# A change to a kernel

A Trainium2 kernel in raw Bass. Each change is traced through the code before it is run; then its result is given, and at the end why.

## The inputs

The reference program's inputs, by name, type and shape:

~~~text
L0_attn_encodings: float32 [1, 4096, 256]
L0_attn_attn_W: float32 [256, 768]
L0_attn_attn_b: float32 [768]
L0_attn_out_W: float32 [256, 256]
L0_attn_out_b: float32 [256]
L0_ffn_gate_w: float32 [256, 64]
L0_ffn_shared_gate_w: float32 [256, 1]
L0_ffn_shared_gate_up_w: float32 [256, 1024]
L0_ffn_shared_down_w: float32 [512, 256]
L0_ffn_expert_gate_up_w: float32 [64, 256, 256]
L0_ffn_expert_down_w: float32 [64, 128, 256]
L0_c: float32 [1, 256]
L0_wmod: float32 [256, 1536]
L1_attn_W_qkv: float32 [16, 256, 48]
L1_attn_W_out: float32 [16, 16, 256]
L1_ffn_gate_w: float32 [12, 256]
L1_ffn_expert_bias: float32 [12]
L1_ffn_w1: float32 [8, 512, 256]
L1_ffn_w2: float32 [8, 256, 512]
L1_c: float32 [1, 256]
L1_wmod: float32 [256, 1536]
~~~

## The kernel

This version passes the check below. Parts that the changes do not touch are left out, as marked.

~~~python
import concourse.bass as bass
import numpy as np
from concourse import mybir
from contextlib import ExitStack
F32 = mybir.dt.float32
BF16 = mybir.dt.bfloat16
I32 = mybir.dt.int32
U32 = mybir.dt.uint32
ALU = mybir.AluOpType
ACT = mybir.ActivationFunctionType
AX = mybir.AxisListType
P = 128
T = 4096
D = 256
KD = D // P
NT = T // P
CH = 512
NC = T // CH
TPC = CH // P
H = 16
HS = D // H
EPS = 1e-5
MASKED = -1e30
PARTS = 3
PAIRS = [(0, 0), (1, 0), (2, 0), (0, 1), (1, 1), (0, 2)]
SR = len(PAIRS) * HS
# ... lines 27 to 33 stand in the diff
IS = 512
ROW0 = D + E0
E1, EZ, F1 = 8, 4, 512
ET = E1 + EZ
class Env:
    pass
def new_sem(nc, e, name):
    e.sems.append(e.layer.enter_context(nc.semaphore(name)))
    return e.sems[-1]
def recycle_semaphores(nc, e):
    with nc.Block() as block:
        @block.sync
        def _(sp):
            for s in e.sems:
                sp.sem_clear(s)
    e.layer.close()
    e.sems = []
def settle(eng):
    eng.nop(nofuse=True)
def flat(ap):
    return ap.rearrange("p o d -> p (o d)")
def setup(nc, e, a):
    with ExitStack() as ctx:
        def sb(name, shape, dt=F32):
            return ctx.enter_context(nc.sbuf_tensor(name, shape, dt))
        def sem(name):
            return new_sem(nc, e, name)
# ... lines 61 to 68 left out
        rows = ctx.enter_context(nc.psum_tensor("rows", [P, 10, D], F32))
# ... lines 70 to 73 left out
        step = sem("setup_step")
        NS = 11
        with nc.Block() as block:
            @block.sync
            def _(sp):
# ... lines 79 to 91 left out
                for c in range(NC):
                    sp.dma_start(e.X[:, c * TPC:(c + 1) * TPC, :], xv[c]).then_inc(x_loaded, 16)
                sp.wait_ge(x_loaded, 16 * NC)
            @block.gpsimd
            def _(pool):
# ... lines 97 to 101 left out
                nc.gpsimd.memset(e.sum4[:, :], 0.0).then_inc(pool_step, 1)
# ... lines 103 to 109 left out
                for g in range(4):
                    pool.wait_ge(pool_step, 6 + g)
                    nc.gpsimd.affine_select(out=e.sum4[:, :], in_=e.sum4[:, :], compare_op=ALU.not_equal, fill=1.0,
                                            base=-VC * g, pattern=[[-1, VC]], channel_multiplier=1).then_inc(pool_step, 1)
                pool.wait_ge(const_made, 3)
                pool.wait_ge(pool_step, 10)
                nc.gpsimd.tensor_copy(e.ident_b[:, :], e.ident[:, :]).then_inc(const_made, 1)
# ... lines 117 to 121 left out
            def _(dve):
                n = [0]
                def link(ins):
                    n[0] += 1
                    ins.then_inc(step, 1)
                    dve.wait_ge(step, n[0])
                dve.wait_ge(silu_done, 1)
                dve.wait_ge(pool_step, 5)
                for l in range(2):
                    for k in range(KD):
                        nc.vector.tensor_scalar(c_rep[:, l, k, :], e.ones[:, :], c_silu[:, l, k:k + 1], None, ALU.mult).then_inc(rep_done, 1)
                dve.wait_ge(mod_done, 1)
                nc.vector.tensor_scalar(e.bias_qk[:, 0:KD], e.bias_qk[:, 0:KD], HS ** -0.5, None, ALU.mult)
# ... lines 135 to 139 left out
                nc.vector.tensor_copy(e.row_sb0[:, :], rows[:, 2, :])
                nc.vector.tensor_scalar(e.row_cb0[:, :], rows[:, 3, :], 1.0, None, ALU.add)
                nc.vector.tensor_copy(e.row_sb1[:, :], rows[:, 6, :])
                nc.vector.tensor_scalar(e.row_cb1[:, :], rows[:, 7, :], 1.0, None, ALU.add)
                for src, dst in ((0, e.row_ga0), (1, e.row_gb0), (4, e.row_ga1), (5, e.row_gb1)):
                    link(nc.vector.tensor_scalar(guard[:, 1, :], rows[:, src, :], 0.0, 2.0, ALU.is_ge, ALU.mult))
                    link(nc.vector.tensor_scalar(guard[:, 1, :], guard[:, 1, :], 1.0, None, ALU.subtract))
                    link(nc.vector.tensor_tensor(guard[:, 0, :], guard[:, 1, :], rows[:, src, :], ALU.mult))
                    link(nc.vector.tensor_scalar(guard[:, 0, :], guard[:, 0, :], 0.25, None, ALU.max))
                    link(nc.vector.tensor_tensor(dst[:, :], guard[:, 0, :], guard[:, 1, :], ALU.mult))
                link(nc.vector.tensor_tensor(e.row_ga1[:, :], e.row_ga1[:, :], rows[:, 8, :], ALU.mult))
                for k in range(KD):
                    nc.vector.tensor_tensor(e.w_out0[:, k, :], w_out0_raw[:, k, :], e.row_ga0[:, :], ALU.mult)
                link(nc.vector.tensor_tensor(e.b_out0[:, :], b_out0_raw[:, :], e.row_ga0[0:1, :], ALU.mult))
            @block.tensor
            def _(pe):
# ... lines 156 to 165 left out
                for j, (l, w) in enumerate(((0, 2), (0, 5), (0, 3), (0, 4), (1, 2), (1, 5), (1, 3), (1, 4))):
                    for k in range(KD):
                        nc.tensor.matmul(rows[:, j, :], c_rep[:, l, k, :], wmod[:, l, k, w * D:(w + 1) * D],
                                         start=(k == 0), stop=(k == KD - 1))
                for k in range(KD):
                    last = nc.tensor.matmul(rows[:, 8, :], e.ones[:, :], w_out1[:, k, :], start=(k == 0), stop=(k == KD - 1))
                last.then_inc(mod_done, 1)
def norm_stats(nc, e, dve, tag, step, stats_ready, root_done, src):
    n = 0
    for t in range(NT):
        nc.vector.bn_stats(e.bn6[:, t, :], src(t)).then_inc(step, 1)
    n += NT
    dve.wait_ge(step, n)
    for t in range(NT):
        nc.vector.bn_aggr(e.mv[:, t, :], e.bn6[:, t, :]).then_inc(step, 1)
    n += NT
    dve.wait_ge(step, n)
    nc.vector.tensor_scalar(e.var[:, :], e.mv[:, :, 1], EPS, None, ALU.add).then_inc(stats_ready, 1)
    dve.wait_ge(root_done, 1)
    nc.vector.reciprocal(e.rstd[:, :], e.root[:, :]).then_inc(step, 1)
    dve.wait_ge(step, n + 1)
    nc.vector.tensor_tensor(e.newt[:, :], e.rstd[:, :], e.rstd[:, :], ALU.mult).then_inc(step, 1)
    dve.wait_ge(step, n + 2)
    nc.vector.tensor_tensor(e.newt[:, :], e.newt[:, :], e.var[:, :], ALU.mult).then_inc(step, 1)
    dve.wait_ge(step, n + 3)
    nc.vector.tensor_scalar(e.newt[:, :], e.newt[:, :], -0.5, 1.5, ALU.mult, ALU.add).then_inc(step, 1)
    dve.wait_ge(step, n + 4)
    nc.vector.tensor_tensor(e.rstd[:, :], e.rstd[:, :], e.newt[:, :], ALU.mult).then_inc(step, 1)
    dve.wait_ge(step, n + 5)
    return n + 5
def project(nc, e, l, w_qkv, bias_v):
    with ExitStack() as ctx:
        def sb(name, shape, dt=F32):
            return ctx.enter_context(nc.sbuf_tensor(f"{name}{l}", shape, dt))
        def ps(name, shape):
            return ctx.enter_context(nc.psum_tensor(f"{name}{l}", shape, F32))
# ... lines 202 to 209 left out
        part = sb("part", [P, 2, PARTS, CH], BF16)
# ... lines 211 to 213 left out
        w_loaded, step, stats_ready, root_done = sem("w_loaded"), sem("step"), sem("stats"), sem("root")
# ... lines 215 to 221 left out
        with nc.Block() as block:
            @block.sync
            def _(sp):
                sp.dma_start(w[:, :, :, :], w_qkv.rearrange("(k p) s n -> p s k n", p=P)).then_inc(w_loaded, 16)
                if bias_v is not None:
                    sp.dma_start(bv[:, :], bias_v.to_broadcast([P, D])).then_inc(w_loaded, 16)
                def body(i):
                    for u in range(2):
                        for m in range(M):
# ... lines 231 to 235 left out
                            sp.dma_start(dst[:, g * P:(g + 1) * P, bass.ds(i * 2 * CH + u * CH, CH)].rearrange("s r t -> r s t"),
# ... lines 237 to 242 left out
            def _(dve):
                if bias_v is None:
                    nc.vector.memset(bv[:, :], 0.0).then_inc(step, 1)
                    dve.wait_ge(step, 1)
                norm_stats(nc, e, dve, l, sem("norm_step"), stats_ready, root_done, lambda t: e.X[:, t, :])
                if bias_v is not None:
                    dve.wait_ge(w_loaded, 32)
                def normalise(i, u):
                    for t in range(TPC):
                        tile = i * 2 * TPC + u * TPC + t
                        nc.vector.tensor_scalar(xn[:, u, t, :], flat(e.X[:, bass.ds(tile, 1), :]),
                                                e.mv[:, bass.ds(tile, 1), 0], e.rstd[:, bass.ds(tile, 1)],
                                                ALU.subtract, ALU.mult).then_inc(xn_ready, 1)
                def rests(i, u, m):
                    dve.wait_ge(first_ready, i * 2 * M + u * M + m + 1)
                    nc.vector.tensor_tensor(rest[:, m % 2, :], t32[:, m % 2, :], part[:, m % 2, 0, :], ALU.subtract).then_inc(rest_ready, 1)
                with dve.Fori(0, NC // 2, 1) as i:
                    for u in range(2):
                        normalise(i, u)
                        for m in range(M):
                            rests(i, u, m)
                        for q in range(TPC // 2):
                            dve.wait_ge(v_ready, i * 2 * 2 + u * 2 + q + 1)
                            for r in range(2):
                                tile = i * 2 * TPC + u * TPC + q * 2 + r
                                nc.vector.tensor_tensor(
                                    e.V[:, :, bass.ds(tile, 1), :].rearrange("p h o c -> p h (o c)"),
# ... lines 270 to 272 left out
            def _(act):
                act.wait_ge(stats_ready, 1)
                nc.scalar.activation(e.root[:, :], e.var[:, :], ACT.Sqrt).then_inc(root_done, 1)
                with act.Fori(0, NC // 2, 1) as i:
                    for u in range(2):
# ... lines 278 to 281 left out
                        for m in range(M):
                            n = i * 2 * M + u * M + m
                            act.wait_ge(qk_ready, n + 1)
                            scale = HS ** -0.5 if m < KD else 1.0
# ... lines 286 to 288 left out
                            else:
                                nc.scalar.activation(t32[:, m % 2, :], qk[:, m % 2, :], ACT.Copy, scale=scale).then_inc(t32_ready, 1)
                            act.wait_ge(t32_ready, n + 1)
                            act.wait_ge(stored[m % 2], (i * M + u * (M // 2) + m // 2) * 16)
                            nc.scalar.activation(part[:, m % 2, 0, :], t32[:, m % 2, :], ACT.Copy).then_inc(first_ready, 1)
                            act.wait_ge(rest_ready, n + 1)
                            nc.scalar.activation(part[:, m % 2, 1, :], rest[:, m % 2, :], ACT.Copy).then_inc(second_ready, 1)
            @block.gpsimd
            def _(pool):
                with pool.Fori(0, NC // 2, 1) as i:
                    for u in range(2):
                        for m in range(M):
                            pool.wait_ge(second_ready, i * 2 * M + u * M + m + 1)
                            nc.gpsimd.tensor_tensor(part[:, m % 2, 2, :], rest[:, m % 2, :], part[:, m % 2, 1, :],
                                                    ALU.subtract).then_inc(third_ready, 1)
            @block.tensor
            def _(pe):
                pe.wait_ge(w_loaded, 16 if bias_v is None else 32)
                with pe.Fori(0, NC // 2, 1) as i:
                    for u in range(2):
                        for k in range(KD):
                            pe.wait_ge(xn_ready, i * 2 * TPC + (u + 1) * TPC)
                            pe.wait_ge(hT_ready, i * 2 * KD + u * KD)
                            for t in range(TPC):
                                last = nc.tensor.transpose(tp[:, k, t * P:(t + 1) * P], xn[:, u, t, k * P:(k + 1) * P], e.ident[:, :])
                            last.then_inc(tp_ready, 1)
                        pe.wait_ge(hT_ready, i * 2 * KD + (u + 1) * KD)
                        for m in range(M):
# ... lines 317 to 320 left out
                            for k in range(KD):
                                last = nc.tensor.matmul(qk[:, m % 2, :], w[:, m // KD, k, (m % KD) * P:(m % KD + 1) * P],
                                                        hT[:, u, k, :], start=(k == 0), stop=(k == KD - 1))
                            last.then_inc(qk_ready, 1)
                        for q in range(TPC // 2):
                            pe.wait_ge(v_taken, i * 2 * TPC + u * TPC)
                            for r in range(2):
                                t = q * 2 + r
                                for k in range(KD):
                                    last = nc.tensor.matmul(vp[:, q, r, :], hT[:, u, k, t * P:(t + 1) * P], w[:, 2, k, :],
                                                            start=(k == 0), stop=(k == KD - 1))
                            last.then_inc(v_ready, 1)
def chunk_plan():
    plan = []
    for h in range(2):
        for j in reversed(range(NC)):
            for u in range(j + 1):
                plan.append((h, j, u, u == 0, u == j))
    return plan
def attention(nc, e, l):
    plan = chunk_plan()
    with ExitStack() as ctx:
        def sb(name, shape, dt=F32):
            return ctx.enter_context(nc.sbuf_tensor(f"{name}_a{l}", shape, dt))
        def ps(name, shape):
            return ctx.enter_context(nc.psum_tensor(f"{name}_a{l}", shape, F32))
        def sem(name):
            return new_sem(nc, e, f"at{l}_{name}")
        q_stack = [sb(f"q_stack{p}", [P, T], BF16) for p in range(2)]
        k_stack = [sb(f"k_stack{p}", [P, T], BF16) for p in range(2)]
# ... lines 351 to 365 stand in the diff
        top_ready, top_taken = sem("top_ready"), sem("top_taken")
        neg_ready, neg_rows_ready, neg_rows_set = sem("neg_ready"), sem("neg_rows_ready"), sem("neg_rows_set")
        out_ready, out_taken = sem("out_ready"), sem("out_taken")
        recip_done, step = sem("recip_done"), sem("step")
        LOADS = 2 * len(PAIRS) * 16
        ITERS = H // 2
        CHUNKS = 2 * NC
        def chunks_before(n):
            return (n // SLOTS) * CHUNKS + sum(1 for x in plan[:n % SLOTS] if x[4])
# ... lines 375 to 381 stand in the diff
                def load(p, head):
                    for n, (a, b) in enumerate(PAIRS):
                        sp.dma_start(q_stack[p][n * HS:(n + 1) * HS, :], e.q_heads[a, bass.ds(head, 1), :, :].rearrange("o r t -> (o r) t")
                                     ).then_inc(loaded[p], 16)
                        sp.dma_start(k_stack[p][n * HS:(n + 1) * HS, :], e.k_heads[b, bass.ds(head, 1), :, :].rearrange("o r t -> (o r) t")
                                     ).then_inc(loaded[p], 16)
                load(0, 0)
                load(1, 1)
                with sp.Fori(0, ITERS - 1, 1) as i:
                    for p in range(2):
                        sp.wait_ge(scores_ready, i * 2 * SLOTS + 2 * (HEAD2 * (p + 1)))
                        load(p, i * 2 + 2 + p)
                sp.wait_ge(scores_ready, (ITERS - 1) * 2 * SLOTS + 2 * HEAD2)
                load(0, 0)
                sp.wait_ge(loaded[0], LOADS * (ITERS + 1))
            @block.gpsimd
            def _(pool):
                for p in range(2):
                    nc.gpsimd.memset(k_stack[p][SR:P, :], 1.0).then_inc(ones_set, 1)
                pool.wait_ge(ones_set, 2)
                nc.gpsimd.memset(v_head[:, :, :, HS:VC], 0.0).then_inc(ones_set, 1)
                pool.wait_ge(ones_set, 3)
                nc.gpsimd.memset(v_head[:, :, :, HS:HS + 1], 1.0).then_inc(ones_set, 1)
                def stage(p, head):
                    nc.gpsimd.tensor_copy(v_head[:, p, :, 0:HS], e.V[:, bass.ds(head, 1), :, :].rearrange("p o t c -> p (o t) c")
                                          ).then_inc(v_staged, 1)
# ... lines 408 to 410 left out
                with pool.Fori(0, ITERS - 1, 1) as i:
                    for p in range(2):
                        pool.wait_ge(pv_done, i * SLOTS + HEAD2 * (p + 1))
                        stage(p, i * 2 + 2 + p)
            @block.tensor
            def _(pe):
                def main_scores(i, n, half):
                    h, j, u, first, last = plan[n % SLOTS]
                    if n > 0:
                        pe.wait_ge(exp_done, i * 2 * SLOTS + 2 * n + half - 1)
                    if half == 0 and first:
                        pe.wait_ge(neg_rows_set, i * CHUNKS + chunks_before(n) + 1)
                    for b in range(2):
                        kb = 2 * half + b
                        diag = u == j
                        c0 = P * kb if diag and j else 0
                        last_mm = nc.tensor.matmul(scores[:, half, b, c0:CH],
                                                   k_stack[h][0:MR, u * CH + kb * P:u * CH + (kb + 1) * P],
                                                   q_stack[h][0:MR, j * CH + c0:(j + 1) * CH], start=True, stop=not diag)
                        if diag:
                            m0 = P * kb if j else 0
                            last_mm = nc.tensor.matmul(scores[:, half, b, m0:P * (kb + 1)], e.ident_b[:, :],
                                                       e.mask_q[:, CH - (P * kb - m0):CH + P], start=False, stop=True)
                    last_mm.then_inc(scores_ready, 1)
                def top_scores(i, n, t):
                    h, j, u, first, last = plan[n % SLOTS]
                    m = 4 * n + t
                    if m >= 2:
                        pe.wait_ge(top_taken, i * TPC * SLOTS + m - 1)
                    if t == 0 and j == NC - 1 and first:
                        pe.wait_ge(loaded[h], i * LOADS + (n // SLOTS + 1) * LOADS)
                    diag = u == j
                    width = P * (t + 1) if diag else CH
                    last_mm = nc.tensor.matmul(tops[:, m % 2, 0:width], q_stack[h][0:SR, j * CH + t * P:j * CH + (t + 1) * P],
                                               k_stack[h][0:SR, u * CH:u * CH + width], start=True, stop=not diag)
# ... lines 446 to 469 stand in the diff
                    pe.wait_ge(exp_done, i * 2 * SLOTS + 2 * n + 2)
                    if first:
                        pe.wait_ge(acc_saved, i * CHUNKS + chunks_before(n))
                        if j == NC - 1:
                            pe.wait_ge(v_staged, i * 2 + h + 1)
                    for kb in range(TPC):
                        c0 = P * kb if u == j and j else 0
                        last_mm = nc.tensor.matmul(acc[VC * kb:VC * (kb + 1), c0:CH], v_head[:, h, u * TPC + kb, :],
                                                   prob[:, n % RING, kb, c0:CH], start=first, stop=last, skip_group_check=True)
                    last_mm.then_inc(pv_done, 1)
                pe.wait_ge(ones_set, 4)
                pe.wait_ge(loaded[1], LOADS)
                for n in range(LOOK):
# ... lines 483 to 489 stand in the diff
                    for n in range(SLOTS):
                        ahead = n + LOOK
                        main_scores(i, n + 1, 0)
                        top_scores(i, ahead, 0)
# ... lines 494 to 513 stand in the diff
                    c0 = 2 * P if u == j and j and half else 0
                    nc.scalar.activation(prob[:, n % RING, 2 * half:2 * half + 2, c0:CH], scores[:, half, :, c0:CH], ACT.Exp
                                         ).then_inc(exp_done, 1)
                def save(i, n):
                    act.wait_ge(pv_done, i * SLOTS + n + 1)
                    if chunks_before(n):
                        act.wait_ge(out_ready, i * CHUNKS + chunks_before(n))
                    nc.scalar.activation(acc_sb[:, :], acc[:, :], ACT.Copy).then_inc(acc_saved, 1)
                for n in range(LOOK):
                    if plan[n][4]:
                        neg_rows_out(0, chunks_before(n))
                with act.Fori(0, ITERS, 1) as i:
                    for n in range(SLOTS):
                        if n >= RING:
# ... lines 528 to 583 stand in the diff
            return new_sem(nc, e, f"po_{name}")
        o_in = ctx.enter_context(nc.sbuf_tensor("o_in", [P, 2, TPC, D], F32))
        oT = ctx.enter_context(nc.sbuf_tensor("oT", [P, 2, KD, CH], F32))
        tp = ctx.enter_context(nc.psum_tensor("po_tp", [P, KD, CH], F32))
        y = ctx.enter_context(nc.psum_tensor("po_y", [P, 2, TPC, D], F32))
        staged, turned, oT_ready, y_ready, added = sem("staged"), sem("turned"), sem("oT"), sem("y"), sem("added")
        with nc.Block() as block:
            @block.gpsimd
            def _(pool):
                with pool.Fori(0, NC // 2, 1) as i:
                    for u in range(2):
                        pool.wait_ge(turned, i * 2)
                        nc.gpsimd.tensor_copy(o_in[:, u, :, :], e.O[:, bass.ds(i * 2 * TPC + u * TPC, TPC), :]).then_inc(staged, 1)
            @block.tensor
            def _(pe):
                with pe.Fori(0, NC // 2, 1) as i:
                    for u in range(2):
                        pe.wait_ge(staged, i * 2 + u + 1)
                        pe.wait_ge(oT_ready, (i * 2 + u) * KD)
                        for k in range(KD):
                            for t in range(TPC):
                                last = nc.tensor.transpose(tp[:, k, t * P:(t + 1) * P], o_in[:, u, t, k * P:(k + 1) * P], e.ident[:, :])
                        last.then_inc(turned, 1)
                        pe.wait_ge(oT_ready, (i * 2 + u + 1) * KD)
                        pe.wait_ge(added, i * 2)
                        for t in range(TPC):
                            for k in range(KD):
                                nc.tensor.matmul(y[:, u, t, :], oT[:, u, k, t * P:(t + 1) * P], e.w_out0[:, k, :], start=(k == 0), stop=False)
                            last = nc.tensor.matmul(y[:, u, t, :], e.ones[0:1, :], e.b_out0[:, :], start=False, stop=True)
                        last.then_inc(y_ready, 1)
            @block.scalar
            def _(act):
                with act.Fori(0, NC // 2, 1) as i:
                    for u in range(2):
                        act.wait_ge(turned, i * 2 + u + 1)
                        for k in range(KD):
                            nc.scalar.activation(oT[:, u, k, :], tp[:, k, :], ACT.Copy).then_inc(oT_ready, 1)
            @block.vector
            def _(dve):
                with dve.Fori(0, NC // 2, 1) as i:
                    for u in range(2):
                        dve.wait_ge(y_ready, i * 2 + u + 1)
                        x = e.X[:, bass.ds(i * 2 * TPC + u * TPC, TPC), :]
                        nc.vector.tensor_tensor(x, y[:, u, :, :], x, ALU.add).then_inc(added, 1)
def feed_norm(nc, e, l, gate_w, gate_bias, outs):
    with ExitStack() as ctx:
        def sb(name, shape, dt=F32):
            return ctx.enter_context(nc.sbuf_tensor(f"fn{l}_{name}", shape, dt))
        def ps(name, shape):
            return ctx.enter_context(nc.psum_tensor(f"fn{l}_{name}", shape, F32))
        def sem(name):
            return new_sem(nc, e, f"fn{l}_{name}")
        G = outs
# ... lines 637 to 650 left out
        ld, step, stats_ready, root_done = sem("ld"), sem("step"), sem("stats"), sem("root")
        xn_ready, turned, hT_ready, rows_ready, lg_ready, lg_taken = sem("xn"), sem("turned"), sem("hT"), sem("rows"), sem("lg"), sem("lg_taken")
# ... lines 653 to 656 left out
        NL = 1 if gate_bias is None else 2
        with nc.Block() as block:
            @block.sync
            def _(sp):
                sp.dma_start(gw[:, :, :], gate_w.rearrange("(k p) n -> p k n", p=P)).then_inc(ld, 16)
                if gate_bias is not None:
                    sp.dma_start(gb[:, :], gate_bias).then_inc(ld, 16)
                if l == 0:
                    table = e.table.rearrange("(c t p) w -> c p t w", t=TPC, p=P)
                    with sp.Fori(0, NC // 2, 1) as i:
                        for u in range(2):
                            sp.wait_ge(rows_ready, i * 2 + u + 1)
                            sp.dma_start(table[bass.ds(i * 2 + u, 1), :, :, 0:D].rearrange("o p t w -> (o p) t w"), row_h[:, u, :, :]).then_inc(stored, 16)
                    sp.wait_ge(stored, 16 * NC)
            @block.vector
            def _(dve):
                norm_stats(nc, e, dve, l, sem("norm_step"), stats_ready, root_done, lambda t: e.X[:, t, :])
                if l == 0:
                    dve.wait_ge(rank_ready, 1)
                    nc.vector.tensor_copy(rank[:, :], rank_i[:, :]).then_inc(step, 1)
                    dve.wait_ge(step, 1)
                STEPS = 2
                with dve.Fori(0, NC // 2, 1) as i:
                    for u in range(2):
                        dve.wait_ge(rows_ready, i * 2)
                        dve.wait_ge(turned, i * 2)
                        for t in range(TPC):
                            tile = i * 2 * TPC + u * TPC + t
                            nc.vector.tensor_scalar(xn[:, u, t, :], flat(e.X[:, bass.ds(tile, 1), :]), e.mv[:, bass.ds(tile, 1), 0],
                                                    e.rstd[:, bass.ds(tile, 1)], ALU.subtract, ALU.mult).then_inc(xn_ready, 1)
                        dve.wait_ge(lg_ready, i * 2 + u + 1)
                        logits = e.logits[:, bass.ds(i * 2 * TPC + u * TPC, TPC), :]
                        nc.vector.tensor_copy(logits, lg[:, :, 0:G]).then_inc(lg_taken, 1)
                        if l == 0:
# ... lines 691 to 698 left out
                            nc.vector.tensor_tensor(e.chosen[:, bass.ds(i * 2 * TPC + u * TPC, TPC), :], lg[:, :, 0:E0], left[:, :, :], ALU.not_equal).then_inc(scaled, 1)
                            dve.wait_ge(scaled, i * 2 + u + 1)
                            dve.wait_ge(sel_turned, i * 2)
                            nc.vector.tensor_tensor(sel[:, u, :, :], e.chosen[:, bass.ds(i * 2 * TPC + u * TPC, TPC), :],
                                                    rank[:, bass.ds(i * 2 * TPC + u * TPC, TPC)].rearrange("p (t o) -> p t o", o=1).to_broadcast([P, TPC, E0]),
                                                    ALU.mult).then_inc(sel_ready, 1)
            @block.gpsimd
            def _(pool):
                if l == 0:
                    nc.gpsimd.iota(rank_i[:, :], [[-P, NT]], base=T, channel_multiplier=-1).then_inc(rank_ready, 1)
                with pool.Fori(0, NC // 2, 1) as i:
                    for u in range(2):
# ... lines 711 to 714 left out
                        else:
                            dst = e.H[:, bass.ds(i * 2 * TPC + u * TPC, TPC), :]
                        wide = lambda row: row[:, :].rearrange("p (o d) -> p o d", o=1).to_broadcast([P, TPC, D])
                        nc.gpsimd.tensor_tensor(dst, xn[:, u, :, :], wide(row_c), ALU.mult).then_inc(copied, 1)
# ... lines 719 to 722 left out
            def _(act):
                act.wait_ge(stats_ready, 1)
                nc.scalar.activation(e.root[:, :], e.var[:, :], ACT.Sqrt).then_inc(root_done, 1)
                with act.Fori(0, NC // 2, 1) as i:
                    for u in range(2):
                        act.wait_ge(turned, i * 2 + u + 1)
                        act.wait_ge(lg_ready, i * 2)
                        for k in range(KD):
                            nc.scalar.activation(hTc[:, u, k, :], tp[:, k, :], ACT.Identity,
                                                 bias=e.col[:, sb_ + k:sb_ + k + 1], scale=e.col[:, cb + k:cb + k + 1]).then_inc(hT_ready, 1)
                            nc.scalar.activation(e.hT[:, k, bass.ds(i * 2 * CH + u * CH, CH)], tp[:, k, :], ACT.Identity,
                                                 bias=e.col[:, sb_ + k:sb_ + k + 1], scale=e.col[:, cb + k:cb + k + 1]).then_inc(hT_ready, 1)
                        if l == 0:
                            act.wait_ge(sel_turned, i * 2 + u + 1)
                            nc.scalar.activation(e.order[E0 * u:E0 * (u + 1), bass.ds(i * CH, CH)], turned_sel[E0 * u:E0 * (u + 1), :], ACT.Copy).then_inc(order_ready, 1)
            @block.tensor
            def _(pe):
                pe.wait_ge(ld, 16 * NL)
                with pe.Fori(0, NC // 2, 1) as i:
                    for u in range(2):
                        pe.wait_ge(xn_ready, i * 2 * TPC + (u + 1) * TPC)
                        pe.wait_ge(hT_ready, (i * 2 + u) * 2 * KD)
                        for k in range(KD):
                            for t in range(TPC):
                                last = nc.tensor.transpose(tp[:, k, t * P:(t + 1) * P], xn[:, u, t, k * P:(k + 1) * P], e.ident[:, :])
                        last.then_inc(turned, 1)
# ... lines 749 to 752 left out
                        for t in range(TPC):
                            for k in range(KD):
                                last = nc.tensor.matmul(lg[:, t, 0:G], hTc[:, u, k, t * P:(t + 1) * P], gw[:, k, :],
                                                        start=(k == 0), stop=(k == KD - 1 and gate_bias is None))
                            if gate_bias is not None:
                                last = nc.tensor.matmul(lg[:, t, 0:G], e.ones[0:1, :], gb[:, :], start=False, stop=True)
                        last.then_inc(lg_ready, 1)
                        if l == 0:
                            pe.wait_ge(sel_ready, i * 2 + u + 1)
                            pe.wait_ge(order_ready, i * 2 + u)
                            for t in range(TPC):
                                last = nc.tensor.matmul(turned_sel[E0 * u:E0 * (u + 1), t * P:(t + 1) * P], sel[:, u, t, :], e.ident[:, :],
                                                        start=True, stop=True)
                            last.then_inc(sel_turned, 1)
def shared_expert(nc, e, a):
    with ExitStack() as ctx:
        def sb(name, shape, dt=F32):
            return ctx.enter_context(nc.sbuf_tensor(f"se_{name}", shape, dt))
        def ps(name, shape):
            return ctx.enter_context(nc.psum_tensor(f"se_{name}", shape, F32))
        def sem(name):
            return new_sem(nc, e, f"se_{name}")
        FT = IS // P
# ... lines 776 to 795 left out
        with nc.Block() as block:
            @block.sync
            def _(sp):
# ... lines 799 to 803 left out
                with sp.Fori(0, NC, 1) as i:
                    sp.wait_ge(x_ready, i + 1)
                    sp.dma_start(xs[bass.ds(i, 1)].rearrange("o p t d -> (o p) t d"), e.X[:, bass.ds(i * TPC, TPC), :]).then_inc(stored, 16)
# ... lines 807 to 812 left out
            def _(dve):
# ... lines 814 to 819 left out
                wide = lambda s: small[:, s, :].rearrange("p (t o) -> p t o", o=1).to_broadcast([P, NT, E0])
                link(nc.vector.tensor_reduce(small[:, 0, :], experts, AX.X, ALU.max))
                nc.vector.tensor_tensor(weight[:, :, :], experts, wide(0), ALU.subtract).then_inc(softmax_in, 1)
# ... lines 823 to 826 left out
                nc.vector.tensor_tensor(weight[:, :, :], weight[:, :, :], wide(2), ALU.mult).then_inc(weight_ready, 1)
                dve.wait_ge(tanh_done, 1)
                nc.vector.tensor_scalar(sig[:, :], sig[:, :], 0.5, 0.5, ALU.mult, ALU.add).then_inc(sig_ready, 1)
                dve.wait_ge(sig_ready, 1)
                with dve.Fori(0, NC // 2, 1) as i:
                    for u in range(2):
                        for f in range(FT):
                            m = u * FT + f
                            dve.wait_ge(silu_ready, i * 2 * FT + m + 1)
                            nc.vector.tensor_tensor(aT[:, u, f, :], silu[:, m % 2, :], up[:, m % 2, 1, :], ALU.mult).then_inc(a_ready, 1)
                            if f % 2 == 0:
# ... lines 838 to 845 left out
                                nc.vector.tensor_copy(cand[:, bass.ds(i * 2 * rounds * 8 + r * 8, 8)], eight[:, r, :]).then_inc(found, 1)
                        dve.wait_ge(y_ready, i * 2 + u + 1)
                        for t in range(TPC):
                            tile = i * 2 * TPC + u * TPC + t
                            nc.vector.scalar_tensor_tensor(shared_y[:, u, t, :], y[:, t, :], sig[:, bass.ds(tile, 1)], e.row_gb0[:, :],
                                                           ALU.mult, ALU.mult).then_inc(y_taken, 1)
# ... lines 852 to 876 left out
            def _(pe):
                pe.wait_ge(ld, 32)
                with pe.Fori(0, NC // 2, 1) as i:
                    for u in range(2):
                        for f in range(FT):
                            m = u * FT + f
                            pe.wait_ge(a_ready, i * 2 * FT + max(m - 1, 0))
                            for s in range(2):
                                for k in range(KD):
                                    last = nc.tensor.matmul(up[:, m % 2, s, :], wu[:, k, s * IS + f * P:s * IS + (f + 1) * P],
                                                            e.hT[:, k, bass.ds(i * 2 * CH + u * CH, CH)], start=(k == 0), stop=(k == KD - 1))
                            last.then_inc(up_ready, 1)
                        pe.wait_ge(a_ready, i * 2 * FT + (u + 1) * FT)
                        pe.wait_ge(y_taken, i * 2 * TPC + u * TPC)
                        for t in range(TPC):
                            for f in range(FT):
                                last = nc.tensor.matmul(y[:, t, :], aT[:, u, f, t * P:(t + 1) * P], wd[:, f, :], start=(f == 0), stop=(f == FT - 1))
                        last.then_inc(y_ready, 1)
                pe.wait_ge(chain, 4 + 2 * (CAP // 8))
                nc.tensor.transpose(tk[:, :], first[:, :], e.ident[0:E0, 0:E0]).then_inc(tk_ready, 1)
def routed_experts(nc, e, a):
    R = 4
    with ExitStack() as ctx:
        def sb(name, shape, dt=F32):
            return ctx.enter_context(nc.sbuf_tensor(f"re_{name}", shape, dt))
        def ps(name, shape):
            return ctx.enter_context(nc.psum_tensor(f"re_{name}", shape, F32))
# ... lines 904 to 907 left out
        rows = sb("rows", [P, R, ROW0])
# ... lines 909 to 924 left out
        with nc.Block() as block:
            @block.sync
            def _(sp):
                with sp.Fori(0, E0 // R, 1) as i:
                    for r in range(R):
                        sp.wait_ge(y_ready, i * R)
                        sp.dma_start(wu[:, r, :, :], a.L0_up[bass.ds(i * R + r, 1)].rearrange("o (k p) n -> p (o k) n", p=P)).then_inc(w_loaded[r], 16)
# ... lines 932 to 952 left out
            def _(pe):
                def turn(i, r):
                    pe.wait_ge(gathered[r], i * 16 + 16)
                    pe.wait_ge(rT_ready, i * R + max(r - 1, 0))
                    for k in range(KD):
                        last = nc.tensor.transpose(tp[:, r % 2, k, :], rows[:, r, k * P:(k + 1) * P], e.ident[:, :])
                    last.then_inc(tp_ready, 1)
                with pe.Fori(0, E0 // R, 1) as i:
                    for r in range(R):
# ... lines 962 to 965 left out
                        for k in range(KD):
                            last = nc.tensor.matmul(up[:, r % 2, :], rT[:, r % 2, k, :], wu[:, r, k, :], start=(k == 0), stop=(k == KD - 1))
# ... lines 968 to 1030 left out
def feed_experts(nc, e, a):
    with ExitStack() as ctx:
        def sb(name, shape, dt=F32):
            return ctx.enter_context(nc.sbuf_tensor(f"fe_{name}", shape, dt))
        def ps(name, shape):
            return ctx.enter_context(nc.psum_tensor(f"fe_{name}", shape, F32))
        def sem(name):
            return new_sem(nc, e, f"fe_{name}")
        FT = F1 // P
# ... lines 1040 to 1058 left out
        with nc.Block() as block:
# ... lines 1060 to 1142 left out
            def _(pe):
                def hidden(i, p, c):
                    m = p * NC + c
                    for f in range(FT):
                        pe.wait_ge(a_ready, (i * 2 * NC + m - 1) * FT + f + 1 if m else i * 2 * NC * FT)
                        for k in range(KD):
                            last = nc.tensor.matmul(hid[:, f, :], w1[:, p, k, f * P:(f + 1) * P], e.hT[:, k, c * CH:(c + 1) * CH],
                                                    start=(k == 0), stop=(k == KD - 1))
                        last.then_inc(hid_ready, 1)
                def down(i, p, c):
# ... lines 1153 to 1155 left out
                    for t in range(TPC):
                        for f in range(FT):
                            last = nc.tensor.matmul(y[:, c % 2, t, :], aT[:, c % 2, f, t * P:(t + 1) * P], w2[:, p, f, :],
# ... lines 1159 to 1168 left out
def program(nc, a, stop=99):
    e = Env()
    with ExitStack() as ctx:
# ... lines 1172 to 1174 left out
        def sb(name, shape, dt=F32):
            return ctx.enter_context(nc.sbuf_tensor(name, shape, dt))
        def dram(name, shape, dt=F32):
            return nc.dram_tensor(name, shape, dt, kind="Internal").ap()
        e.X = sb("X", [P, NT, D])
        e.ident, e.ident_b = sb("ident", [P, P]), sb("ident_b", [P, P], BF16)
        e.ones, e.sum4 = sb("ones", [P, P]), sb("sum4", [P, VC])
# ... lines 1182 to 1193 left out
        with ExitStack() as att:
            e.V = att.enter_context(nc.sbuf_tensor("V", [P, H, NT, HS], F32))
            e.O = att.enter_context(nc.sbuf_tensor("O", [P, NT, D], F32))
# ... lines 1197 to 1205 left out
        with ExitStack() as ffn:
            e.hT = ffn.enter_context(nc.sbuf_tensor("hT_0", [P, KD, T], F32))
# ... lines 1208 to 1221 left out
        with ExitStack() as att:
            e.V = att.enter_context(nc.sbuf_tensor("V1", [P, H, NT, HS], F32))
            e.O = att.enter_context(nc.sbuf_tensor("O1", [P, NT, D], F32))
# ... lines 1225 to 1230 left out
        with ExitStack() as ffn:
            e.hT = ffn.enter_context(nc.sbuf_tensor("hT_1", [P, KD, T], F32))
            e.H = ffn.enter_context(nc.sbuf_tensor("H_1", [P, NT, D], F32))
# ... lines 1234 to 1284 left out
~~~

## The check

Each version is built for the chip and then run in the instruction-level simulator with its race detector on. The run must end, and the outputs must be finite and agree with the reference within bounds. A version can fail by a data race, a semaphore race, a deadlock, NaN or inf, wrong values, a read of memory that it has not written, or a refusal by the build. The simulator fills memory that was never written with NaN and refuses most reads of bytes that still belong to an earlier tile.

## Change 1, to the kernel above

~~~diff
--- before.py
+++ after.py
@@ -27,7 +27,7 @@
 MR = SR + PARTS
 VC = 32
 QUADS = NC * (NC + 1) // 2
-LOOK = 11
+LOOK = 12
 SLOTS = 2 * QUADS
 RING = 3
 E0, I0, CAP, TOPK = 64, 128, 128, 8
@@ -351,15 +351,17 @@
         v_head = sb("v_head", [P, 2, NT, VC])
         prob = sb("prob", [P, RING, TPC, CH])
         acc_sb = sb("acc_sb", [P, CH])
-        block_max = sb("block_max", [P, TPC, NC])
+        block_max = sb("block_max", [P, 2, TPC, NC])
         neg_max = sb("neg_max", [P, TPC])
-        neg_rest = sb("neg_rest", [P, 2, TPC])
+        neg_rest = sb("neg_rest", [P, TPC])
         neg_part = sb("neg_part", [P, TPC, PARTS], BF16)
         recip = sb("recip", [P, TPC])
         scores = ps("scores", [P, 2, 2, CH])
         tops = ps("tops", [P, 2, CH])
         acc = ps("acc", [P, CH])
         aux = ps("aux", [P, CH])
+        neg_ps = aux[:, 0:CH // 2].bitcast(BF16)
+        out_ps = aux[:, CH // 2:CH // 2 + TPC * VC].rearrange("p (t c) -> p t c", t=TPC)
         loaded = [sem("loaded0"), sem("loaded1")]
         ones_set, v_staged = sem("ones_set"), sem("v_staged")
         scores_ready, exp_done, pv_done, acc_saved = sem("scores_ready"), sem("exp_done"), sem("pv_done"), sem("acc_saved")
@@ -375,7 +377,7 @@
         def chunk_of(c):
             return (c // NC) % 2, NC - 1 - c % NC
         HEAD2 = QUADS
-        assert not plan[LOOK - 1][4] and not plan[LOOK - 2][4] and SLOTS % RING == 0
+        assert SLOTS % RING == 0 and not any(plan[LOOK - d][4] for d in (1, 2, 3))
         with nc.Block() as block:
             @block.sync
             def _(sp):
@@ -446,24 +448,18 @@
                     if diag:
                         last_mm = nc.tensor.matmul(tops[:, m % 2, t * P:width], e.ident_b[:, :], e.mask_k[:, :], start=False, stop=True)
                     last_mm.then_inc(top_ready, 1)
-                def aux_free(i, rows, outs):
-                    if rows:
-                        pe.wait_ge(neg_rows_set, i * CHUNKS + rows)
-                    if outs is not None:
-                        pe.wait_ge(out_taken, i * CHUNKS + outs)
-                def neg_rows(i, c, outs):
+                def neg_rows(i, c):
                     pe.wait_ge(neg_ready, i * CHUNKS + c + 1)
-                    aux_free(i, c, outs)
+                    if c:
+                        pe.wait_ge(neg_rows_set, i * CHUNKS + c)
                     for t in range(TPC):
-                        last_mm = nc.tensor.matmul(aux[SR:SR + PARTS, t * P:(t + 1) * P], neg_part[:, t, :], e.ident_b[:, :],
-                                                   start=True, stop=True)
+                        last_mm = nc.tensor.transpose(neg_ps[SR:SR + PARTS, t * P:(t + 1) * P], neg_part[:, t, :], e.ident_b[:, :])
                     last_mm.then_inc(neg_rows_ready, 1)
-                def outputs(i, c, rows):
+                def outputs(i, c):
                     pe.wait_ge(acc_saved, i * CHUNKS + c + 1)
-                    aux_free(i, rows, c)
+                    pe.wait_ge(out_taken, i * CHUNKS + c)
                     for t in range(TPC):
-                        last_mm = nc.tensor.matmul(aux[:, t * VC:(t + 1) * VC], acc_sb[:, t * P:(t + 1) * P], e.sum4[:, :],
-                                                   start=True, stop=True)
+                        last_mm = nc.tensor.matmul(out_ps[:, t, :], acc_sb[:, t * P:(t + 1) * P], e.sum4[:, :], start=True, stop=True)
                     last_mm.then_inc(out_ready, 1)
                 def weigh(i, n):
                     h, j, u, first, last = plan[n]
@@ -483,7 +479,7 @@
                     for t in range(TPC):
                         top_scores(0, n, t)
                     if plan[n][4]:
-                        neg_rows(0, chunks_before(n), None)
+                        neg_rows(0, chunks_before(n))
                 main_scores(0, 0, 0)
                 main_scores(0, 0, 1)
                 with pe.Fori(0, ITERS, 1) as i:
@@ -494,20 +490,19 @@
                         main_scores(i, n + 1, 1)
                         top_scores(i, ahead, 1)
                         top_scores(i, ahead, 2)
-                        if plan[(ahead - 1) % SLOTS][4]:
-                            neg_rows(i, chunks_before(ahead - 1), chunks_before(max(n - 1, 0)))
+                        if plan[(ahead - 2) % SLOTS][4]:
+                            neg_rows(i, chunks_before(ahead - 2))
                         weigh(i, n)
                         top_scores(i, ahead, 3)
                         if n > 0 and plan[n - 1][4]:
-                            outputs(i, chunks_before(n - 1), chunks_before(ahead))
-                        if n == SLOTS - 1:
-                            outputs(i, CHUNKS - 1, chunks_before(ahead))
+                            outputs(i, chunks_before(n - 1))
+                    outputs(i, CHUNKS - 1)
             @block.scalar
             def _(act):
                 def neg_rows_out(i, c):
                     act.wait_ge(neg_rows_ready, i * CHUNKS + c + 1)
                     h, j = chunk_of(c)
-                    nc.scalar.activation(q_stack[h][SR:SR + PARTS, j * CH:(j + 1) * CH], aux[SR:SR + PARTS, :], ACT.Copy).then_inc(neg_rows_set, 1)
+                    nc.scalar.activation(q_stack[h][SR:SR + PARTS, j * CH:(j + 1) * CH], neg_ps[SR:SR + PARTS, :], ACT.Copy).then_inc(neg_rows_set, 1)
                 def exps(i, n, half):
                     h, j, u, first, last = plan[n % SLOTS]
                     act.wait_ge(scores_ready, i * 2 * SLOTS + 2 * n + half + 1)
@@ -528,56 +523,63 @@
                             act.wait_ge(pv_done, i * SLOTS + n - RING + 1)
                         exps(i, n, 0)
                         exps(i, n, 1)
-                        if n and plan[(n + LOOK - 2) % SLOTS][4]:
-                            neg_rows_out(i, chunks_before(n + LOOK - 2))
+                        if n and plan[(n + LOOK - 3) % SLOTS][4]:
+                            neg_rows_out(i, chunks_before(n + LOOK - 3))
                         if n and plan[n - 1][4]:
                             save(i, n - 1)
-                    if plan[(SLOTS + LOOK - 2) % SLOTS][4]:
-                        neg_rows_out(i, chunks_before(SLOTS + LOOK - 2))
                     save(i, SLOTS - 1)
             @block.vector
             def _(dve):
-                CHAIN = 4
-                def tops_down(i, n):
+                CHAIN = 3
+                def top(i, n, t):
                     h, j, u, first, last = plan[n % SLOTS]
+                    m = 4 * n + t
+                    dve.wait_ge(top_ready, i * TPC * SLOTS + m + 1)
+                    width = P * (t + 1) if u == j else CH
+                    nc.vector.tensor_reduce(block_max[:, j % 2, t, u:u + 1], tops[:, m % 2, 0:width], AX.X, ALU.max).then_inc(top_taken, 1)
+                def negate(i, n, s):
+                    j, c = plan[n % SLOTS][1], chunks_before(n)
+                    seen = i * CHUNKS * CHAIN + CHAIN * c
+                    if s == 0:
+                        dve.wait_ge(top_taken, i * TPC * SLOTS + TPC * (n + 1))
+                        if c:
+                            dve.wait_ge(neg_rows_ready, i * CHUNKS + c)
+                        nc.vector.tensor_reduce(neg_part[:, :, 0], block_max[:, j % 2, :, 0:j + 1], AX.X, ALU.max, negate=True)
+                        nc.vector.tensor_reduce(neg_max[:, :], block_max[:, j % 2, :, 0:j + 1], AX.X, ALU.max, negate=True).then_inc(step, 1)
+                    elif s == 1:
+                        dve.wait_ge(step, seen + 1)
+                        nc.vector.tensor_tensor(neg_rest[:, :], neg_max[:, :], neg_part[:, :, 0], ALU.subtract).then_inc(step, 1)
+                    elif s == 2:
+                        dve.wait_ge(step, seen + 2)
+                        nc.vector.tensor_copy(neg_part[:, :, 1], neg_rest[:, :]).then_inc(step, 1)
+                    else:
+                        dve.wait_ge(step, seen + 3)
+                        nc.vector.tensor_tensor(neg_part[:, :, 2], neg_rest[:, :], neg_part[:, :, 1], ALU.subtract).then_inc(neg_ready, 1)
+                def normalise(i, c, s):
+                    h, j = chunk_of(c)
+                    if s == 0:
+                        dve.wait_ge(out_ready, i * CHUNKS + c + 1)
+                        nc.vector.reciprocal(recip[:, :], out_ps[:, :, HS]).then_inc(recip_done, 1)
+                    else:
+                        dve.wait_ge(recip_done, i * CHUNKS + c + 1)
+                        nc.vector.tensor_tensor(e.O[:, j * TPC:(j + 1) * TPC, bass.ds((i * 2 + h) * HS, HS)],
+                                                out_ps[:, :, 0:HS], recip[:, :].rearrange("p (t o) -> p t o", o=1).to_broadcast([P, TPC, HS]),
+                                                ALU.mult).then_inc(out_taken, 1)
+                def tops_down(i, n, out_chunk):
                     for t in range(TPC):
-                        m = 4 * n + t
-                        dve.wait_ge(top_ready, i * TPC * SLOTS + m + 1)
-                        width = P * (t + 1) if u == j else CH
-                        nc.vector.tensor_reduce(block_max[:, t, u:u + 1], tops[:, m % 2, 0:width], AX.X, ALU.max).then_inc(top_taken, 1)
-                    if last:
-                        c = chunks_before(n)
-                        links = i * CHUNKS * CHAIN + CHAIN * c
-                        dve.wait_ge(top_taken, i * TPC * SLOTS + TPC * (n + 1))
-                        nc.vector.tensor_reduce(neg_max[:, :], block_max[:, :, 0:j + 1], AX.X, ALU.max, negate=True).then_inc(step, 1)
-                        dve.wait_ge(step, links + 1)
-                        if c > 0:
-                            dve.wait_ge(neg_rows_ready, i * CHUNKS + c)
-                        nc.vector.tensor_copy(neg_part[:, :, 0], neg_max[:, :]).then_inc(step, 1)
-                        dve.wait_ge(step, links + 2)
-                        nc.vector.tensor_tensor(neg_rest[:, 0, :], neg_max[:, :], neg_part[:, :, 0], ALU.subtract).then_inc(step, 1)
-                        dve.wait_ge(step, links + 3)
-                        nc.vector.tensor_copy(neg_part[:, :, 1], neg_rest[:, 0, :]).then_inc(step, 1)
-                        dve.wait_ge(step, links + 4)
-                        nc.vector.tensor_tensor(neg_part[:, :, 2], neg_rest[:, 0, :], neg_part[:, :, 1], ALU.subtract).then_inc(neg_ready, 1)
-                def normalise(i, c):
-                    h, j = chunk_of(c)
-                    dve.wait_ge(out_ready, i * CHUNKS + c + 1)
-                    sums = aux[:, 0:TPC * VC].rearrange("p (t c) -> p t c", t=TPC)
-                    nc.vector.reciprocal(recip[:, :], sums[:, :, HS]).then_inc(recip_done, 1)
-                    dve.wait_ge(recip_done, i * CHUNKS + c + 1)
-                    nc.vector.tensor_tensor(e.O[:, j * TPC:(j + 1) * TPC, bass.ds((i * 2 + h) * HS, HS)],
-                                            sums[:, :, 0:HS], recip[:, :].rearrange("p (t o) -> p t o", o=1).to_broadcast([P, TPC, HS]),
-                                            ALU.mult).then_inc(out_taken, 1)
+                        top(i, n, t)
+                        if n and plan[(n - 1) % SLOTS][4]:
+                            negate(i, n - 1, t)
+                        if out_chunk is not None and t in (1, 3):
+                            normalise(i, out_chunk, t // 2)
                 for n in range(LOOK):
-                    tops_down(0, n)
+                    tops_down(0, n, None)
                 with dve.Fori(0, ITERS, 1) as i:
                     for n in range(SLOTS):
-                        tops_down(i, n + LOOK)
-                        if n > 0 and plan[n - 1][4]:
-                            normalise(i, chunks_before(n - 1))
-                        if n == SLOTS - 1:
-                            normalise(i, CHUNKS - 1)
+                        tops_down(i, n + LOOK, chunks_before(n - 2) if n > 1 and plan[n - 2][4] else None)
+                    for c in (CHUNKS - 2, CHUNKS - 1):
+                        normalise(i, c, 0)
+                        normalise(i, c, 1)
 def project_out(nc, e):
     with ExitStack() as ctx:
         def sem(name):
~~~

### Trace

1. Hunks in order.
   - `LOOK` goes from 11 to 12.
   - `block_max` gains a parity axis. `neg_rest` loses one. `aux` (one bank) is split into `neg_ps` (bytes 0 to 1023 as 512 bf16) and `out_ps` (bytes 1024 to 1535).
   - The assert changes.
   - PE: `aux_free` goes. `neg_rows` becomes bf16 transposes and moves to `ahead - 2`. `outputs` writes `out_ps`.
   - ACT: `neg_rows_out` moves to `n + LOOK - 3`.
   - DVE: `CHAIN` is 3. `negate` is spread over the next slot, and `normalise` over slot n for the chunk that ended at n-2.

2. Plan and assert. QUADS=36, SLOTS=72. The `last` slots are 7, 14, 20, 25, 29, 32, 34, 35, 43, 50, 56, 61, 65, 68, 70, 71. plan[11], plan[10] and plan[9] are not last, and 72 % 3 = 0, so the assert holds. The prologue (slots 0 to 11) negates slot 7 at slot 8 and turns its rows on PE. The loop's first `neg_rows` is at n=4 (slot 14, c=1).

3. New operands. SR=96. The transpose takes [128,3] bf16 to [3,128] bf16 at partitions 96 to 98, which is a column-tile start. The Trainium skill's PSUM page says a 2-byte transpose pairs elements into words. Each run here is 128 elements from a 256-byte boundary, so every element lands at its own address. The page also allows bf16 reads of PSUM on ScalarE. The transpose clears the bank's written bits in its quadrant, but each `out_ps` matmul is start and stop in one, so no open sum is lost. By tensor sizes the growth is 128 - 16 = 112 bytes per partition.

4. Does the three-link chain count correctly? With `seen = 48i + 3c`, s=0 raises `step` once (on its second reduce), s=1 once and s=2 once. The waits are seen+1, +2 and +3, which agrees. The first reduce into `neg_part[:, :, 0]` has no increment, but the second reduce follows it on the FIFO queue and its increment is awaited. The reduce is a max written to bf16, so it rounds once and sums nothing. `neg_rest` then takes the exact remainder.

5. Is `block_max` overwritten before `negate` reads it? For slot 7 (j=7, parity 1) the read comes after top(8,0), which writes parity 0. For slot 34 (j=1) the read comes after top(35,0), parity 0. For slot 35 (j=0) it comes after top(36,0), where j=7 has parity 1. Adjacent chunks always differ in parity, so this closes.

6. Can the short chunks deadlock?
   - negate(35) runs in DVE slot 24 at t=0 and waits for `neg_rows` of slot 34, in PE slot 24 after top(36,2). That top needs only top(36,0) taken, which precedes the DVE wait.
   - `neg_rows` of 34 needs `neg_rows_set` of slot 32, from ACT slot 23. PE's main_scores(25,0) already waits for exps(24,0), which is later.
   - In PE slot 25, `neg_rows` of 35 needs the set of 34, done by ACT after exps(25,1). Its scores were issued in PE slot 24.
   - At the end, outputs(15) needs out_taken 15. DVE's trailing normalise(14) supplies it after out_ready 15 from PE slot 71. save(71) needs that same out_ready 15.
   No cycle appears.

7. Wrap. At n=69, `ahead - 2` = 79, so c=16. DVE negated slot 79 in slot 68, and ACT copies it at n=70. main_scores(72,0) in PE slot 71 wants neg_rows_set 17. The prologue's 1 plus 16 per trip meets it.

8. `aux_free` took two waits away: `neg_rows` no longer waits for `out_taken`, and `outputs` no longer waits for `neg_rows_set`. The bytes are now disjoint, but `neg_ps` and `out_ps` are one 2 KiB bank, and both use partitions 96 to 98. The Trainium skill's PSUM page says any two of PE, ACT and DVE on one bank and quadrant collide, disjoint columns included and reads against reads included. Do the remaining waits order them?

9. PE `neg_rows` slots: 4, 10, 15, 19, 22, 24, 25, 33, 40, 46, 51, 55, 58, 60, 61, 69. DVE `normalise` slots: 9, 16, 22, 27, 31, 34, 36, 37, 45, 52, 58, 63, 67, 70, then the tail. For adjacent slots an order exists: in slot 10 `neg_rows` follows top(22,2), which waits for top(22,0) taken, and DVE does that after slot 9's second step. Slots 22 and 58 coincide.

10. Slot 22. On PE, top(34,2) waits only for top(34,0) taken. Then `neg_rows` of slot 32 waits for a `neg_ready` raised in DVE slot 21 and a `neg_rows_set` for chunk 4 (slot 29), from ACT slot 20. On DVE, after top(34,1), `nc.vector.reciprocal(recip[:, :], out_ps[:, :, HS])` needs the `out_ready` raised at the end of PE slot 21. Nothing orders the four transposes against the reciprocal. top(34,3), the next PE wait on DVE, is issued after the transposes. This is a PE write against a DVE read in one bank and quadrant.

11. ACT has the same exposure. In ACT slot 16 `neg_rows_out` of slot 25 reads `neg_ps`, while `normalise` in DVE slot 16 reads `out_ps`; no semaphore joins them. PE outputs of slot 32 (PE slot 33) and `neg_rows_out` of slot 43 (ACT slot 34) are also unordered, since scores(34) were issued before. By contrast PE slot 26 is closed by `acc_saved`, because save(25) follows `neg_rows_out` on ACT.

12. Other data on these paths. `acc_sb` is guarded by `out_ready` in `save`. `recip` rewriting waits for `out_ready`, which PE raises behind its wait for `out_taken`. `out_ps` rewriting waits for `out_taken`. `neg_part` rewriting waits for `neg_rows_ready`. By bytes everything is ordered.

13. Weighing. Counts, values, legality and progress all hold, and byte by byte no overlap is unordered. What remains is the bank shared by `neg_ps` and `out_ps`: the removed `aux_free` waits were the only general order, and slots 22 and 58 in every trip put transposes beside the reciprocal. If the detector judges PSUM by bank, this is met first, in the first trip. If it judges by bytes, the version passes. The forecast leans to a bank conflict, with real doubt about the detector's granularity.

Verdict before the run: it fails with a data race (chance of passing: 45 in 100).

### Result

The version deadlocked.

~~~text
DeadlockException: Deadlock detected!
simulate(): machine quiescent with 53 timeline(s) still parked — deadlock:
  core 0 I-1196: parked on SemWait { wait: SyncWait { sync_type: semaphore, id: 137, ant_name: Some("at0_neg_ready"), wait_mode: sem_ge_imm, wait_value: Some(1), wait_reg: None }, receive_overhead_ns: 29 }
  core 0 I-1227: parked on De
~~~

## Trying a fix

The message shows I-1196 parked on `at0_neg_ready` for value 1; it is cut at I-1227. Layer 0's first `neg_rows(0, 0)` asks for that value in the PE prologue at n=7. PE has then issued 32 tops. The change moved the DVE's `negate` for slot 7 into `tops_down(0, 8, None)`, behind `top(0, 8, 0)`, which waits for `top_ready` 33. The 33rd top stands behind the parked PE wait, so neither side moves. Step 2 placed both events but missed this circle. PE must issue slot 8's four tops before asking for `neg_ready`, since the last link runs after `top(0, 8, 3)`. Delaying the PE prologue turn by one slot does that and keeps the spread chain. The loop already uses `ahead - 2`, behind slot `ahead - 1`'s tops.

~~~diff
--- before.py
+++ after.py
@@ -479,6 +479,6 @@
                     for t in range(TPC):
                         top_scores(0, n, t)
-                    if plan[n][4]:
-                        neg_rows(0, chunks_before(n))
+                    if n and plan[n - 1][4]:
+                        neg_rows(0, chunks_before(n - 1))
                 main_scores(0, 0, 0)
                 main_scores(0, 0, 1)
~~~

PE issues tops 33 to 36 before it waits, so all four links of `negate` can run and raise `neg_ready` to 1. The prologue still turns only slot 7; plan[8] to plan[11] are not last, so the counts stay. ACT takes the rows before its loop. The risk that remains is the bank shared by `neg_ps` and `out_ps`, unordered at slot 22, which the deadlock hid; a detector that works by bytes would accept it. Chance of passing: 75 in 100.

The patched version failed with a data race.

~~~text
PsumBankConflict: PSUM bank conflict (core 0): Activation READ(aux_a0) and the earlier PE WRITE(aux_a0) both use PSUM bank 7, partitions 96-127, and nothing orders them: the earlier instruction is PE instruction #550 and engine Activation is only synchronized with PE instructions through #541. Two engines may not access one 2048-byte PSUM bank within the same 32-partition quadrant at the same time, reads included and whether or not their bytes overlap (here partitions 0-127 on PE and 96-98 on Activation): the bank is one single-ported RAM per partition and the hardware does not arbitrate. On trn2 the NEFF runs to completion and NRT reports TRAINIUM_NC_ERROR_TYPE_PSUM_COLLISION (NRT_EXEC_COMPLETED_WITH_ERR, code 1004), a colliding read can return corrupted data and a colliding Activation or DVE write is mostly dropped; measured for every pairing of a PE write, an Activation read or write and a DVE read or write in one block, clean across quadrants and across banks. Order the two with a semaphore wait, or put them on different banks. (neuron-cc's scheduler fences such pairs, in a pass 
~~~

### A second try, on top of the first

The first fault is gone: the run passes the prologue, and the bank conflict that the deadlock hid now shows. The Activation read of `aux_a0`, partitions 96-98, is `neg_rows_out`; the PE write #550, partitions 0-127, is an `outputs`, and Activation is ordered only through #541. Steps 8 to 11 named this class; the cut message does not give the slot. `neg_rows` must wait for `out_taken` of every `outputs` issued, and `outputs` for `neg_rows_set` of every `neg_rows` issued; through PE this also orders ACT against DVE. The counts are `chunks_before(n - 1)` and `chunks_before(ahead - 1)`. At slots 22 and 58 the former needs that slot's `normalise`, whose second step stands behind `top(i, ahead, 3)`, issued after `neg_rows`. So its steps move to t=0 and t=1. No spare bank exists: the four tensors fill eight.

~~~diff
--- before.py
+++ after.py
@@ -449,6 +449,8 @@
                         last_mm = nc.tensor.matmul(tops[:, m % 2, t * P:width], e.ident_b[:, :], e.mask_k[:, :], start=False, stop=True)
                     last_mm.then_inc(top_ready, 1)
-                def neg_rows(i, c):
+                def neg_rows(i, c, outs):
                     pe.wait_ge(neg_ready, i * CHUNKS + c + 1)
+                    if outs is not None:
+                        pe.wait_ge(out_taken, i * CHUNKS + outs)
                     if c:
                         pe.wait_ge(neg_rows_set, i * CHUNKS + c)
@@ -456,6 +458,7 @@
                         last_mm = nc.tensor.transpose(neg_ps[SR:SR + PARTS, t * P:(t + 1) * P], neg_part[:, t, :], e.ident_b[:, :])
                     last_mm.then_inc(neg_rows_ready, 1)
-                def outputs(i, c):
+                def outputs(i, c, rows):
                     pe.wait_ge(acc_saved, i * CHUNKS + c + 1)
+                    pe.wait_ge(neg_rows_set, i * CHUNKS + rows)
                     pe.wait_ge(out_taken, i * CHUNKS + c)
                     for t in range(TPC):
@@ -480,5 +483,5 @@
                         top_scores(0, n, t)
                     if n and plan[n - 1][4]:
-                        neg_rows(0, chunks_before(n - 1))
+                        neg_rows(0, chunks_before(n - 1), None)
                 main_scores(0, 0, 0)
                 main_scores(0, 0, 1)
@@ -492,10 +495,10 @@
                         top_scores(i, ahead, 2)
                         if plan[(ahead - 2) % SLOTS][4]:
-                            neg_rows(i, chunks_before(ahead - 2))
+                            neg_rows(i, chunks_before(ahead - 2), chunks_before(max(n - 1, 0)))
                         weigh(i, n)
                         top_scores(i, ahead, 3)
                         if n > 0 and plan[n - 1][4]:
-                            outputs(i, chunks_before(n - 1))
-                    outputs(i, CHUNKS - 1)
+                            outputs(i, chunks_before(n - 1), chunks_before(ahead - 1))
+                    outputs(i, CHUNKS - 1, chunks_before(SLOTS + LOOK - 2))
             @block.scalar
             def _(act):
@@ -571,6 +574,6 @@
                         if n and plan[(n - 1) % SLOTS][4]:
                             negate(i, n - 1, t)
-                        if out_chunk is not None and t in (1, 3):
-                            normalise(i, out_chunk, t // 2)
+                        if out_chunk is not None and t < 2:
+                            normalise(i, out_chunk, t)
                 for n in range(LOOK):
                     tops_down(0, n, None)
~~~

Every group on `aux` now waits for the readers of all earlier groups, so PE, ACT and DVE take turns on the bank. The risk is a new circle. At slots 22 and 58 `normalise` needs only tops 0 and 1, issued before `neg_rows`. At slots 15, 33, 51 and 69 `outputs` needs an ACT copy behind scores already issued and ahead of the next `save`. The tail asks for 17 rows, all set by ACT slot 70. A conflict elsewhere remains possible. Chance of passing: 85 in 100.

The patched version passed the check.

The run confirms both cures together, though the patched version was not run on a chip. `neg_rows` and `outputs` again wait for the readers of `aux`, which orders the shared bank. That takes back the removal of `aux_free` and gives up the overlap of turning rows with normalising; `normalise` keeps two separate steps, now at t=0 and t=1. That move was not tested alone. No further printed place calls for mending.

## Why change 1 failed

Two rules decide the case. The first is arithmetic on the code: an engine that waits for a result must already have issued every input of that result that it supplies itself. Before the change `tops_down` ran the whole chain for slot `n` within slot `n`, so the tops issued before `neg_rows` sufficed.

The second is the bank rule of the Trainium skill's PSUM page, which the checker applies by bank and quadrant and not by bytes. Before the change `aux_free` made PE wait for both readers of `aux`.

A chip would hang at the first fault and, with that mended, could meet the second: the Trainium skill's page on debugging hangs lists unsatisfiable semaphore waits as a cause, and its PSUM page says that such accesses, when they fall together, raise an error and can corrupt a read.

The trace in hindsight. Step 2 placed the negation of slot 7 at slot 8 without placing the PE wait against the PE tops of slot 8. Step 6 then sought cycles only in loop slots and at the end, and its closing "No cycle appears" is false for the whole version. So step 13's claim that progress holds had no support for the prologue, and it is false there. Comparing `neg_ready` 1 after 32 tops with `top_ready` 33 would have shown the cycle.

Steps 8 to 11 found a real second fault, and the second run settled the doubt of step 13: the detector judges PSUM by bank and quadrant. Disjoint bytes did not excuse the pair. The pair reported, an Activation read after an `outputs` write, is of the kind in step 11; it is not the transposes beside the reciprocal that steps 10 and 13 put first. The forecast of a data race therefore named a fault that the deadlock hid. The patched version restores both waits. It also runs the `normalise` steps after the first two tops, because at slots 22 and 58 a wait for `out_taken` ahead of the fourth top would otherwise have closed a new circle.

To carry over. When a producer's work is delayed until the next slot's input arrives, recheck each consumer wait in the prologue as well as the loop: the waiting engine must already have issued that input. When one PSUM bank is split by bytes, keep the waits that order any two engines that use the same 32-partition quadrant of it.
